# A change to a kernel

A Trainium2 kernel in raw Bass. Each change is traced through the code before it is run; then its result is given, and at the end why.

## The kernel

This version passes the check below. Parts that the changes do not touch are left out, as marked.

~~~python
from contextlib import ExitStack, contextmanager
import numpy as np
import concourse.bass as bass
from concourse import mybir
from concourse.alu_op_type import AluOpType as ALU
F32 = mybir.dt.float32
I32 = mybir.dt.int32
U32 = mybir.dt.uint32
BF16 = mybir.dt.bfloat16
ACT = mybir.ActivationFunctionType
AX = mybir.AxisListType
ds = bass.ds
P = 128
N = 3125
F = 64
M = 32
NC = -(-N // P)
NP = NC * P
# ... lines 19 to 24 left out
EP = 4 * QE
T = EP // P
QT = T // 4
ST = BLK // P
PAD_NODE = N
ND5 = 5
HI = 25
XW = 126
LOW = 128
# ... lines 34 to 37 left out
PB = 8
# ... lines 39 to 43 left out
LN_EPS = 1e-5
assert ND * DB >= N and EP >= E and ND * DB <= NP
assert HI * LOW == NP and IT >= WIN + T2 - 1 and IT % P == 0 and CB % 2 == 0 and CB <= NB
class Steps:
    def __init__(self, eng, sem, base=0):
        self.eng, self.sem, self.base, self.n = eng, sem, base, 0
    def mark(self, ins):
        ins.then_inc(self.sem, 1)
        self.n += 1
    def do(self, ins):
        self.mark(ins)
        self.eng.wait_ge(self.sem, self.base + self.n)
class Phase:
    def __init__(self, nc, ctx, name):
        self.nc, self.ctx, self.name = nc, ctx, name
        self.sems = []
    def sb(self, name, shape, dt=F32):
        return self.ctx.enter_context(self.nc.sbuf_tensor(f"{self.name}_{name}", shape, dt))
    def ps(self, name, shape, dt=F32):
        return self.ctx.enter_context(self.nc.psum_tensor(f"{self.name}_{name}", shape, dt))
    def sem(self, name):
        self.sems.append(self.nc.alloc_semaphore(f"{self.name}_{name}"))
        return self.sems[-1]
# ... lines 67 to 71 left out
        ph = Phase(nc, ctx, name)
# ... lines 73 to 75 left out
def chunked(dram, lo=0, hi=NP):
# ... lines 77 to 79 left out
def row(vec):
    return vec.rearrange("(o n) -> o n", o=1)
# ... lines 82 to 121 left out
        cleared, loaded, projected = (ph.sem(n) for n in ("cleared", "loaded", "projected"))
        last_in, zeroed, got_rows, idx_ready, copied = (ph.sem(n) for n in ("last_in", "zeroed", "got_rows", "idx_ready", "copied"))
        stored, dv, po, first_ready, spread = (ph.sem(n) for n in ("stored", "dv", "po", "first_ready", "spread"))
# ... lines 125 to 286 left out
            s.do(dve.tensor_scalar(keep["last"][:, :], keep["last"][:, :], -1.0, None, ALU.add))
# ... lines 288 to 290 left out
            s.do(dve.tensor_tensor(bound_tile[:, 0, :], keep["first"][:, :], away[:, :], ALU.subtract))
            s.do(dve.tensor_tensor(bound_tile[:, 0, :], bound_tile[:, 0, :], has[:, :], ALU.mult))
            dve.tensor_tensor(keep["first_idx"][:, :], bound_tile[:, 0, :], away[:, :], ALU.add).then_inc(first_ready, 1)
def message_phase(nc, io, dram, keep):
    with phase(nc, "ms") as ph:
# ... lines 296 to 308 left out
        sums = [ph.sb(f"sums{u}", [ND5 * HI, 4 * PB, LOW]) for u in range(2)]
        fold = ph.sb("fold", [ND5 * HI, HI])
# ... lines 311 to 323 left out
        wz, weights, staged, generated, binned, evicted, folded = (ph.sem(n) for n in (
            "wz", "weights", "staged", "generated", "binned", "evicted", "folded"))
        multiplied, mm1, mm2, mm3, act1, act2, act3 = (ph.sem(n) for n in ("multiplied", "mm1", "mm2", "mm3", "act1", "act2", "act3"))
        scanned, turned, masked, turned_out = (ph.sem(n) for n in ("scanned", "turned", "masked", "turned_out"))
        out_st = [ph.sem(f"out_st{u}") for u in range(2)]
        dv, ds0, rows_turned, spread, added = (ph.sem(n) for n in ("dv", "ds0", "rows_turned", "spread", "added"))
        cont_st = [ph.sem(f"cont_st{u}") for u in range(2)]
        sums_st = [ph.sem(f"sums_st{u}") for u in range(2)]
        rows_in = [ph.sem(f"rows_in{u}") for u in range(2)]
        attr_in = [ph.sem(f"attr_in{u}") for u in range(2)]
        seq_in = [ph.sem(f"seq_in{u}") for u in range(2)]
        got = [[ph.sem(f"got{u}_{i}") for i in range(ST)] for u in range(2)]
# ... lines 336 to 346 left out
        def loop(eng, body):
            with eng.Fori(0, CB // 2) as it:
                body(it, True, False)
            for it in range(CB // 2, NB // 2):
                body(it, False, it == NB // 2 - 1)
        @block.sync
        def _(sp):
# ... lines 354 to 377 left out
            with sp.Fori(0, CB // 2):
                for u in range(2):
# ... lines 380 to 384 left out
                    n_out, first = sp.snap(banks), sp.snap(step)
# ... lines 386 to 402 left out
        def _(pool):
            turn = pool.alloc_register("block_turn")
# ... lines 405 to 407 left out
            def body(it):
                for u in range(2):
                    pool.reg_add(turn, turn, 1)
                    now = pool.snap(turn)
                    pool.wait_ge(wz, 1)
                    pool.wait_ge(staged, now)
                    pool.wait_ge(mm1, now)
                    for i in range(ST):
                        for q in range(4):
                            if q == 3 and type(it) is int and (it * 2 + u) * ST + i >= REAL:
                                continue
                            pool.indirect_dma_start(
                                got_s[u][:, i, q, :], None, dram["table_src"],
                                bass.IndirectOffsetOnAxis(st_src[u][:, i, q:q + 1].bitcast(U32), 0)).then_inc(got[u][i], 16)
# ... lines 422 to 426 left out
        def _(dve):
# ... lines 428 to 441 left out
            def stage(b, u):
                dve.tensor_copy(st_src[u][:, :, :].rearrange("p i q -> p q i"),
                                keep["src"][:, :].rearrange("p (q t) -> p q t", q=4)[:, :, ds(b * ST, ST)]).then_inc(staged, 1)
# ... lines 445 to 487 left out
            def body(it, counting, last):
# ... lines 489 to 511 left out
            s.do(dve.tensor_reduce(fold[:, :], keep["ident"][0:ND5 * HI, 0:ND5 * HI].rearrange("p (d h) -> p h d", h=HI), AX.X, ALU.add))
# ... lines 513 to 515 left out
        def _(pe):
# ... lines 517 to 524 left out
            def counts(b, k):
# ... lines 526 to 537 left out
            def body(it, counting, last):
# ... lines 539 to 573 left out
        def _(act):
# ... lines 575 to 578 left out
            def body(it):
# ... lines 580 to 607 left out
def norm_scratch(ph, mid=None, square=None):
    w = {k: ph.sb(f"ln_{k}", [P, NC]) for k in ("mean", "var", "dev", "rstd")}
    w["mid"] = ph.sb("ln_mid", [P, NC, F]) if mid is None else mid
    w["square"] = ph.sb("ln_square", [P, NC, F]) if square is None else square
    w["has_var"], w["has_dev"] = ph.sem("ln_has_var"), ph.sem("ln_has_dev")
    return w
def norm_vector(dve, s, w, k, x, out):
    s.do(dve.tensor_reduce(w["mean"][:, :], x, AX.X, ALU.add))
    s.do(dve.tensor_scalar(w["mean"][:, :], w["mean"][:, :], 1.0 / F, None, ALU.mult))
    s.do(dve.tensor_tensor(w["mid"][:, :, :], x, spread(w["mean"][:, :]), ALU.subtract))
    s.do(dve.tensor_tensor(w["square"][:, :, :], w["mid"][:, :, :], w["mid"][:, :, :], ALU.mult))
    s.do(dve.tensor_reduce(w["var"][:, :], w["square"][:, :, :], AX.X, ALU.add))
    dve.tensor_scalar(w["var"][:, :], w["var"][:, :], 1.0 / F, LN_EPS, ALU.mult, ALU.add).then_inc(w["has_var"], 1)
    dve.wait_ge(w["has_dev"], k)
    s.do(dve.reciprocal(w["rstd"][:, :], w["dev"][:, :]))
    s.mark(dve.tensor_tensor(out, w["mid"][:, :, :], spread(w["rstd"][:, :]), ALU.mult))
def norm_scalar(act, w, k):
    act.wait_ge(w["has_var"], k)
    act.activation(w["dev"][:, :], w["var"][:, :], ACT.Sqrt).then_inc(w["has_dev"], 1)
def node_phase(nc, io, dram, keep):
    with phase(nc, "nd") as ph:
# ... lines 629 to 635 left out
        catT = ph.sb("catT", [P, NP])
        w4, w4u = ph.sb("w4", [P, M]), ph.sb("w4u", [M, M])
        w5, w6 = ph.sb("w5", [M, M]), ph.sb("w6", [M + 1, F])
        u0, b4, b5 = ph.sb("u0", [M, 1]), ph.sb("b4", [M, 1]), ph.sb("b5", [M, 1])
        b4u = ph.sb("b4u", [M, 1])
        a4, a5 = ph.sb("a4", [M, NP]), ph.sb("a5", [M + 1, NP])
        res = ph.sb("res", [P, NC, F])
# ... lines 643 to 650 stand in the diff
        def _(sp):
            for q, e in enumerate(ends):
                sp.dma_start(edge_rows[:, q, :], dram["runs"][e:e + 1, :].to_broadcast([P, 2 * M])).then_inc(rows_in, 16)
# ... lines 654 to 656 left out
            sp.dma_start(w5[:, :], io["L0_gnn_W5"]).then_inc(loaded, 16)
            sp.dma_start(w6[0:M, :], io["L0_gnn_W6"]).then_inc(loaded, 16)
            sp.dma_start(w6[M:M + 1, :], row(io["L0_gnn_b6"])).then_inc(loaded, 16)
# ... lines 660 to 665 stand in the diff
                pool.indirect_dma_start(runs[:, c, :], None, dram["runs"],
                                        bass.IndirectOffsetOnAxis(keep["last_idx"][:, c:c + 1].bitcast(U32), 0)).then_inc(got, 16)
        @block.vector
        def _(dve):
            s = Steps(dve, dv)
            s.mark(dve.memset(a5[M:M + 1, :], 1.0))
            for q, e in enumerate(ends):
                s.do(dve.tensor_scalar(across[:, q, :], keep["first"][:, :], float(e), None, ALU.is_le))
                s.do(dve.scalar_tensor_tensor(across[:, q, :], keep["last"][:, :], float(e), across[:, q, :],
# ... lines 675 to 680 left out
            dve.wait_ge(rows_in, 48)
            dve.wait_ge(got, 16 * NC)
# ... lines 683 to 690 left out
            dve.tensor_tensor(cat[:, :, F + M:P], runs[:, :, M:2 * M], spread(has[:, :], M), ALU.mult).then_inc(joined, 1)
# ... lines 692 to 701 left out
        def _(pe):
# ... lines 703 to 708 left out
            def product(weight, of, rows_, m):
# ... lines 710 to 712 left out
                ins.then_inc(mm, 1)
            pe.wait_ge(copied, 2)
            product(w4[:, :], catT, P, M)
            pe.wait_ge(acted, 1)
            product(w5[:, :], a4, M, M)
            pe.wait_ge(acted, 2)
            for c in range(NC):
                ins = pe.matmul(pt[:, F * c:F * c + F], a5[:, P * c:P * c + P], w6[:, :], start=True, stop=True)
            ins.then_inc(mm, 1)
        @block.scalar
        def _(act):
            act.wait_ge(copied, 2)
            act.wait_ge(mm, 2)
            act.activation(a4[:, :], pt[0:M, 0:NP], ACT.Relu, bias=b4u[:, 0:1]).then_inc(acted, 1)
            act.wait_ge(dv, 1)
            act.wait_ge(mm, 3)
            act.activation(a5[0:M, :], pt[0:M, 0:NP], ACT.Relu, bias=b5[:, 0:1]).then_inc(acted, 1)
            norm_scalar(act, w, 1)
SW = 512
NG = -(-NC // 4)
BLOCKS = [(SW * b, min(SW, N - SW * b)) for b in range(-(-N // SW))]
PAIRS = [(2 * SW * b, min(2 * SW, N - 2 * SW * b)) for b in range(-(-N // (2 * SW)))]
NS = len(PAIRS)
GROUPS = [[(k, min(P, N - P * k)) for k in range(4 * g, min(4 * g + 4, NC))] for g in range(NG)]
HALVES = [(0, 3 * SW), (3 * SW, N)]
# ... lines 738 to 744 stand in the diff
        assert unroll % ring == 0 and unroll % buffers == 0 and unroll <= 4
        self.logs_d = dram["logs"].rearrange("(c p) s -> c p s", p=P)
        self.logs = [ph.sb(f"logs{k}", [P, NP]) for k in range(buffers)]
# ... lines 748 to 756 stand in the diff
        self.flat = self.pa[:, :, :].rearrange("p b n -> p (b n)")
        self.logs_in = [ph.sem(f"logs_in{k}") for k in range(buffers)]
        if counts:
            self.tiny = ph.sb("tiny", [P, 1])
            self.before = [ph.sb(f"before{u}", [P, NP]) for u in range(2)]
            self.prefix_d = dram["prefix"]
            self.counted, self.logged, self.evened = (ph.sem(n) for n in ("counted", "logged", "evened"))
            self.upto_in = [ph.sem(f"upto_in{k}") for k in range(buffers)]
            self.before_in = [ph.sem(f"before_in{u}") for u in range(2)]
            self.stored = [ph.sem(f"stored{k}") for k in range(buffers)]
        self.ready, self.peaked, self.negated, self.exped, self.turned_es, self.even, self.odd, self.weighed, self.summed = (
            ph.sem(n) for n in ("ready", "peaked", "negated", "exped", "turned_es", "even", "odd", "weighed", "summed"))
        self.folded = ph.sem("folded")
    def loop(self, eng, body):
        if self.counts:
            for c in range(NC):
                body(c, c)
            return
        turns = (NC - self.ahead) // self.unroll
        with eng.Fori(0, turns) as it:
            for i in range(self.unroll):
                body(it * self.unroll + i, i)
        for c in range(turns * self.unroll, NC):
            body(c, c)
    def has(self, c):
        return type(c) is not int or c < NC
    def load(self, sp):
# ... lines 784 to 796 left out
        def again(k):
            sp.reg_add(used, used, NS)
            sp.reg_add(done, done, 1)
            n_used, n_done = sp.snap(used), sp.snap(done)
            sp.wait_ge(self.ready, 1)
            sp.wait_ge(self.peaked, n_used)
            sp.dma_start(self.logs[k][:, 0:N], self.logs_d[n_done + (n - 1)]).then_inc(self.logs_in[k], 16)
        with sp.Fori(0, (NC - n) // n):
            for k in range(n):
                again(k)
# ... lines 807 to 813 stand in the diff
                pool.wait_ge(self.peaked, (c - self.buffers + 1) * NS)
                pool.wait_ge(self.stored[k], 16 * (c // self.buffers))
            pool.indirect_dma_start(self.logs[k][:, :], None, self.prefix_d,
                                    bass.IndirectOffsetOnAxis(upto[:, c:c + 1].bitcast(U32), 0)).then_inc(self.upto_in[k], 16)
            if c >= 2:
                pool.wait_ge(self.counted, c - 1)
            pool.indirect_dma_start(self.before[c % 2][:, :], None, self.prefix_d,
# ... lines 821 to 826 stand in the diff
        logs = self.logs[c % self.buffers]
        dve.tensor_tensor(logs[:, 0:N], logs[:, 0:N], self.before[c % 2][:, 0:N], ALU.subtract).then_inc(self.counted, 1)
    def scalar_logs(self, act, c):
        act.wait_ge(self.counted, c + 1)
        for lo, hi in HALVES:
            part = self.logs[c % self.buffers][:, lo:hi]
            act.activation(part, part, ACT.Ln, bias=self.tiny[:, 0:1], scale=float(np.e)).then_inc(self.logged, 1)
    def vector_logs(self, dve, c, h):
        dve.wait_ge(self.logged, c * 2 + h + 1)
        part = self.logs[c % self.buffers][:, HALVES[h][0]:HALVES[h][1]]
        dve.scalar_tensor_tensor(part, part, OFF, part, ALU.mult, ALU.min).then_inc(self.evened, 1)
    def turn(self, pe, ident, c, i, g):
        if g in (0, 3):
            pe.wait_ge(self.exped, c * 2 + (2 if g else 1))
# ... lines 841 to 843 left out
    def apply(self, pe, c, i, w):
        if w == 0:
            pe.wait_ge(self.summed, c + 1)
        if w == NG - 1:
            pe.reg_add(self.evens, self.evens, len(self.by_scalar))
            n = pe.snap(self.evens)
            pe.wait_ge(self.ready, 1)
            pe.wait_ge(self.even, n)
        elif w in self.by_vector:
# ... lines 853 to 855 left out
        for k, m in GROUPS[w]:
            lo = F * (k % 2)
# ... lines 858 to 861 left out
    def fold_sums(self, pe):
        pe.wait_ge(self.summed, NC + 1)
        for c in range(NC):
            ins = pe.matmul(self.flat[:, F * c:F * c + F], self.sums[:, P * c:P * c + P], self.fold[:, :], start=True, stop=True)
        ins.then_inc(self.folded, 1)
# ... lines 867 to 870 left out
    def scalar_even(self, act, c, g):
        act.wait_ge(self.turned_es, c * NG + g + 1)
        to, of = self.group(g)
# ... lines 874 to 887 left out
    def vector_peak(self, dve, c, i, b, scores, scored):
        xs, logs = self.xs[i % self.ring], self.logs[i % self.buffers]
        lo, m = PAIRS[b]
        if b == 0:
# ... lines 892 to 894 left out
            else:
# ... lines 896 to 898 left out
                dve.wait_ge(self.ready, 1)
                dve.wait_ge(self.logs_in[i % self.buffers], n_in)
        dve.reg_add(self.blocks, self.blocks, 1)
        n = dve.snap(self.blocks)
        dve.wait_ge(self.ready, 1)
        dve.wait_ge(scored, n)
        dve.tensor_tensor_reduce(xs[:, lo:lo + m], scores(b, lo, m), logs[:, lo:lo + m],
                                 1.0, -3e38, ALU.add, ALU.max, self.peaks[:, b:b + 1]).then_inc(self.peaked, 1)
    def vector_neg(self, dve, c, i):
        neg = self.neg[i % self.unroll]
        dve.wait_ge(self.peaked, (c + 1) * NS)
        dve.tensor_reduce(neg[:, :], self.peaks[:, :], AX.X, ALU.max).then_inc(self.dv, 1)
        dve.wait_ge(self.dv, c + 1)
        dve.tensor_scalar(neg[:, :], neg[:, :], -1e29, -1.0, ALU.max, ALU.mult).then_inc(self.negated, 1)
    def vector_odd(self, dve, c, g):
        dve.wait_ge(self.turned_es, c * NG + g + 1)
        to, of = self.group(g)
        dve.tensor_copy(to, of).then_inc(self.odd, 1)
    def vector_out(self, dve, c, i):
        dve.wait_ge(self.weighed, c + 1)
        dve.tensor_copy(self.sums[:, ds(c * P, P)], self.pa[:, 7, 0:P]).then_inc(self.summed, 1)
# ... lines 920 to 925 stand in the diff
        dve.wait_ge(self.exped, 2 * NC)
        s.do(dve.tensor_reduce(self.den[:, :], self.parts[:, :].rearrange("p (c h) -> p c h", h=2), AX.X, ALU.add))
        s.do(dve.tensor_scalar(self.den[:, :], self.den[:, :], 1e-30, None, ALU.max))
# ... lines 929 to 992 stand in the diff
                if b == 0:
                    pe.wait_ge(staged, c + 1)
                if not fresh:
                    pe.wait_ge(sm.peaked, c * NS + b - 1)
                lo, m = PAIRS[b]
                q = q_st[i % 3]
                ins = pe.matmul(pa[:, 2 * (b % 2), 0:min(m, SW)], q[0:F, :], kT[0:F, lo:lo + min(m, SW)],
                                start=True, stop=True, tile_position=(0, 0))
                if m > SW:
# ... lines 1002 to 1011 stand in the diff
                def turn(g):
                    sm.turn(pe, keep["ident"][:, :], c, i, g)
                def apply(g):
                    sm.apply(pe, c, i, g)
                turn(0)
                turn(1)
                turn(2)
                look(0)
# ... lines 1020 to 1025 stand in the diff
                turn(5)
                apply(3)
                turn(6)
                look(2)
                look(3)
# ... lines 1031 to 1053 stand in the diff
                    sm.vector_counts(dve, c)
                for c in range(2):
                    for hf in range(2):
# ... lines 1057 to 1071 stand in the diff
                def logs(hf):
                    if l == 0 and sm.has(c + 3):
                        sm.vector_logs(dve, c + 3, hf)
                sm.vector_odd(dve, c, 1)
# ... lines 1076 to 1078 left out
                logs(0)
                sm.vector_odd(dve, c, 5)
                peak(2)
                peak(3)
# ... lines 1083 to 1126 stand in the diff
                sm.scalar_even(act, c, 2)
                if sm.has(c + 3):
                    act.wait_ge(scored, (c + 1) * NS)
                    stage(c + 3, i + 3)
                if sm.has(c + 1):
                    sm.scalar_exp(act, c + 1, i + 1, 0)
                sm.scalar_even(act, c, 4)
# ... lines 1134 to 1143 stand in the diff
SB = 8
TB = 4 * SB
HB = QT // SB
SBLK = SB * P
RING = 3
TURN = 2 * RING
assert HB % TURN == 1 and HB > TURN
assert NC <= TB and HB % 2 == 1 and HB * SB == QT and 2 * H16 == M
def sheaf_tables_phase(nc, io, dram, keep):
    with phase(nc, "st") as ph:
# ... lines 1154 to 1158 left out
        root = ph.sb("root", [P, NC])
        heads = ph.sb("heads", [P, M])
        pt = ph.ps("pt", [P, 7 * 512])
        zero, loaded, turned, copied, mm, rooted, dv, stored, spread = (ph.sem(n) for n in (
# ... lines 1163 to 1166 left out
        def _(sp):
# ... lines 1168 to 1172 left out
            for d in range(D4):
                lo = H16 * d
# ... lines 1175 to 1207 left out
            dve.tensor_copy(mix[:, 2 * H16:2 * H16 + F], keep["ident"][0:F, 0:F])
            s.do(dve.tensor_reduce(same[:, :], keep["ident"][0:F, 0:F].rearrange("p (d f) -> p f d", d=D4), AX.X, ALU.add))
# ... lines 1210 to 1225 left out
def sheaf_phase(nc, io, dram, keep):
    with phase(nc, "sh") as ph:
# ... lines 1228 to 1250 left out
        run = [[ph.sb(f"run{k}_{h}", [P, 512]) for h in range(2)] for k in range(2)]
# ... lines 1252 to 1261 left out
        got = [ph.sem(f"got{r}") for r in range(RING)]
        seq_in = [ph.sem(f"seq_in{u}") for u in range(2)]
        rows_in = [ph.sem(f"rows_in{u}") for u in range(2)]
# ... lines 1265 to 1270 left out
        def loop(eng, body):
            body(1, 0)
            with eng.Fori(0, HB // TURN - 1) as it:
                for c in range(2, TURN + 2):
                    body(c, it)
            for c in range(2, TURN + 2):
                body(c, HB // TURN - 1)
# ... lines 1278 to 1281 left out
        def ring(c, it):
# ... lines 1283 to 1291 left out
        def _(sp):
# ... lines 1293 to 1298 left out
            def load(b, at, c):
                u, r = c % 2, c % RING
                for k in range(4):
                    of = dram["cont"][k:k + 1, ds(at, SBLK)]
# ... lines 1303 to 1330 left out
        def _(pool):
            turn = pool.alloc_register("sheaf_turn")
            pool.reg_mov(turn, 0)
            def body(c, it):
# ... lines 1335 to 1337 left out
                now = pool.snap(turn)
# ... lines 1339 to 1350 left out
        def _(dve):
            dve.memset(w2[:, :], 0.0).then_inc(zero, 1)
            def stage(b, u):
                dve.tensor_copy(st_src[u][:, :, :].rearrange("p i k -> p k i"),
                                keep["src"][:, :].rearrange("p (k t) -> p k t", k=4)[:, :, ds(b * SB, SB)]).then_inc(staged, 1)
# ... lines 1356 to 1382 left out
            def messages(n, r, s, middle=lambda: None, between=lambda: None):
                dve.wait_ge(filled, n * 5 + 5)
                columns = basis[:, :, :, :, :].rearrange("p m k u r -> p (m k) u r")
# ... lines 1386 to 1539 left out
        def _(act):
# ... lines 1541 to 1544 left out
            def sources(c, it):
                r, turns = ring(c, it)
                act.wait_ge(got[r], gathered(number(c, it)) or turns * 512 + 512)
                act.activation(zin[:, :, :], got_s[r][:, :, 0:M], ACT.Copy).then_inc(zined, 1)
            def roots(n):
# ... lines 1550 to 1579 left out
            def body(c, it):
                n, last = number(c, it), number(c - 1, it)
                roots(n)
                if not is_block(n, HB):
                    sources(c + 1, it)
                if not is_block(n, 1):
                    sums_out(last, (0, 1))
                if not is_block(n, HB):
                    hide(number(c + 1, it))
                    entries_out(number(c + 1, it))
                if not is_block(n, 1):
                    sums_out(last, (2, 3))
                    store(last)
# ... lines 1593 to 1596 left out
def sheaf_node_phase(nc, io, dram, keep):
    with phase(nc, "sn") as ph:
        agg = ph.sb("agg", [P, NC, F])
# ... lines 1600 to 1604 left out
        loaded, got, dv, lowered, grew, tanhed = (ph.sem(n) for n in ("loaded", "got", "dv", "lowered", "grew", "tanhed"))
# ... lines 1606 to 1621 left out
                s.do(dve.tensor_scalar(across[:, q, :], keep["first"][:, :], float(e), None, ALU.is_le))
                s.do(dve.scalar_tensor_tensor(across[:, q, :], keep["last"][:, :], float(e), across[:, q, :], ALU.is_gt, ALU.mult))
# ... lines 1624 to 1652 left out
def attention_phase(nc, io, dram, keep, out):
    with phase(nc, "at") as ph:
# ... lines 1655 to 1661 left out
        res = ph.sb("res", [P, NC, F])
        w = norm_scratch(ph)
        sm = Softmax(nc, ph, dram, "a", ring=4, buffers=2, unroll=4, ahead=3, by_scalar=tuple(range(NG)), by_vector=())
        fT = sm.esT[0:F, :, :].rearrange("p k n -> p (k n)")
        sm.dv = ph.sem("peak_steps")
        v, pa, flat = sm.v, sm.pa, sm.flat
        (loaded, turned, copied, mm, low_made, scored, dv, joined, back, normed, done) = (ph.sem(n) for n in (
            "loaded", "turned", "copied", "mm", "low_made", "scored", "dv", "joined", "back", "normed", "done"))
# ... lines 1670 to 1682 left out
        def _(pe):
# ... lines 1684 to 1698 left out
            def body(c, i):
                for g in (0, 1, 2):
                    sm.turn(pe, keep["ident"][:, :], c, i, g)
                for g in (3, 4, 5, 6):
                    sm.apply(pe, c, i, g - 3)
                    sm.turn(pe, keep["ident"][:, :], c, i, g)
                for g in (4, 5, 6):
                    sm.apply(pe, c, i, g)
# ... lines 1707 to 1717 left out
        def _(dve):
# ... lines 1719 to 1728 left out
            def prepare(c, i, b):
                xs = sm.xs[i % 4]
                lo, m = PAIRS[b]
# ... lines 1732 to 1742 left out
            def body(c, i):
                if not sm.has(c + 2):
                    return
                dve.wait_ge(sm.turned_es, c * NG + 1)
                for b in range(NS):
                    prepare(c + 2, i + 2, b)
                    if b:
                        peak(c + 2, i + 2, b - 1)
                peak(c + 2, i + 2, NS - 1)
                sm.vector_neg(dve, c + 2, i + 2)
# ... lines 1753 to 1767 left out
        def _(act):
# ... lines 1769 to 1773 left out
            def body(c, i):
                for g in (0, 1, 2):
                    sm.scalar_even(act, c, g)
                if sm.has(c + 1):
                    sm.scalar_exp(act, c + 1, i + 1, 0)
                for g in (3, 4, 5, 6):
                    sm.scalar_even(act, c, g)
                if sm.has(c + 1):
                    sm.scalar_exp(act, c + 1, i + 1, 1)
                sm.scalar_out(act, c)
            sm.loop(act, body)
            norm_scalar(act, w, 1)
def program(nc, io, out):
    def scratch(name, shape, dt=F32):
        return nc.dram_tensor(name, shape, dt, kind="Internal").ap()
    dram = {
        "table_src": scratch("table_src", (NP, M)), "table_dst": scratch("table_dst", (NP, M)),
        "prefix": scratch("prefix", ((IT + 1) * ND5, NP)), "runs": scratch("runs", (EP, 2 * M)),
        "src_tiles": scratch("src_tiles", (T, P), I32),
        "logs": scratch("logs", (NP, N)),
        "sheaf_src": scratch("sheaf_src", (NP, WS)),
# ... lines 1795 to 1797 left out
    with ExitStack() as ctx:
        def sb(name, shape, dt=F32):
            return ctx.enter_context(nc.sbuf_tensor(name, shape, dt))
        keep = {n: sb(n, [P, NC]) for n in ("nid", "first", "last", "degree", "out_deg")}
# ... lines 1802 to 1804 left out
        keep["ident"] = sb("ident", [P, P])
        keep["x"] = sb("x", [P, NC, F])
        keep["upto"], keep["upto_before"] = sb("upto", [P, NC], I32), sb("upto_before", [P, NC], I32)
        with ExitStack() as ctx:
# ... lines 1809 to 1816 stand in the diff
        with ExitStack() as ctx:
            keep["src_tab"], keep["dst_tab"] = sb("src_tab", [P, NC, WS]), sb("dst_tab", [P, NC, M])
            keep["dis"] = sb("dis", [P, NC])
# ... lines 1820 to 1825 left out
def kernel(**inputs):
# ... lines 1827 to 1833 left out
    of = np.full(EP, PAD_NODE, src.dtype)
# ... lines 1835 to 1855 left out
    io = {k: nc.dram_tensor(f"in_{k}", v.shape, mybir.dt.from_np(v.dtype), kind="ExternalInput").ap()
          for k, v in arrays.items()}
# ... lines 1858 to 1861 left out
~~~

## The check

Each version is built for the chip and then run in the instruction-level simulator with its race detector on. The run must end, and the outputs must be finite and agree with the reference within bounds. A version can fail by a data race, a semaphore race, a deadlock, NaN or inf, wrong values, a read of memory that it has not written, or a refusal by the build. The simulator fills memory that was never written with NaN and refuses most reads of bytes that still belong to an earlier tile.

## Change 1, to the kernel above

~~~diff
--- before.py
+++ after.py
@@ -643,8 +643,8 @@
         w = norm_scratch(ph)
         pt = ph.ps("pt", [P, 7 * 512])
         pu = ph.ps("pu", [P, 512])
-        loaded, got, joined, turned, copied, mm, acted, dv, rows_in = (ph.sem(n) for n in (
-            "loaded", "got", "joined", "turned", "copied", "mm", "acted", "dv", "rows_in"))
+        loaded, got, joined, turned, copied, mm, acted, dv, rows_in, weighted = (ph.sem(n) for n in (
+            "loaded", "got", "joined", "turned", "copied", "mm", "acted", "dv", "rows_in", "weighted"))
         block = ph.block()
         ends = [QE * (q + 1) - 1 for q in range(3)]
         @block.sync
@@ -660,6 +660,8 @@
             sp.dma_start(u0[:, :], column(io["L0_gnn_u"][0, :])).then_inc(loaded, 16)
             sp.dma_start(b4[:, :], column(io["L0_gnn_b4"])).then_inc(loaded, 16)
             sp.dma_start(b5[:, :], column(io["L0_gnn_b5"])).then_inc(loaded, 16)
+            load_conv_weights(sp, io, keep["conv"][0], 0, weighted)
+            sp.wait_ge(weighted, 16 * CONV_LOADS)
         @block.gpsimd
         def _(pool):
             for c in range(NC):
@@ -738,7 +740,7 @@
 AUG = F + 1
 assert NG == 7 and NS == 4
 class Softmax:
-    def __init__(self, nc, ph, dram, l, ring, buffers, unroll, ahead, counts=False, by_scalar=(0, 2, 4, 6), by_vector=(1, 3, 5)):
+    def __init__(self, nc, ph, dram, l, ring, buffers, unroll, ahead, counts=False, by_scalar=(0, 2, 4, 6), by_vector=(1, 3, 5), whole=True):
         self.l, self.ring, self.buffers, self.unroll, self.ahead, self.counts = l, ring, buffers, unroll, ahead, counts
         self.by_scalar, self.by_vector = by_scalar, by_vector
         assert sorted(by_scalar + by_vector) == list(range(NG)) and by_scalar[-1] == NG - 1
@@ -748,9 +750,11 @@
         self.xs = [ph.sb(f"xs{u}", [P, N]) for u in range(ring)]
         self.esT = ph.sb("esT", [P, NC, P])
         self.v = ph.sb("v", [P, NC, F])
-        self.sums = ph.sb("sums", [P, NP])
+        self.sums = ph.sb("sums", [P, NP if whole else ring * P])
         self.fold = ph.sb("fold", [P, F])
-        self.parts, self.den = ph.sb("parts", [P, 2 * NC]), ph.sb("den", [P, NC])
+        self.parts = ph.sb("parts", [P, 2 * NC])
+        if whole:
+            self.den = ph.sb("den_all", [P, NC])
         self.peaks = ph.sb("peaks", [P, NS])
         self.neg = [ph.sb(f"neg{u}", [P, 1]) for u in range(unroll)]
         self.pa = ph.ps("pa", [P, 8, SW])
@@ -807,7 +811,7 @@
         for c in range((NC - n) // n * n, NC):
             if c + n < NC:
                 again(c % n)
-    def pool_counts(self, pool, upto, before):
+    def pool_counts(self, pool, upto, before, after):
         def gather(c):
             k = c % self.buffers
             if c >= self.buffers:
@@ -821,6 +825,7 @@
                                     bass.IndirectOffsetOnAxis(before[:, c:c + 1].bitcast(U32), 0)).then_inc(self.before_in[c % 2], 16)
         for c in range(NC):
             gather(c)
+            after(c)
     def vector_counts(self, dve, c):
         dve.wait_ge(self.upto_in[c % self.buffers], 16 * (c // self.buffers + 1))
         dve.wait_ge(self.before_in[c % 2], 16 * (c // 2 + 1))
@@ -920,6 +925,10 @@
     def scalar_out(self, act, c):
         act.wait_ge(self.weighed, c + 1)
         act.activation(self.sums[:, ds(c * P, P)], self.pa[:, 7, 0:P], ACT.Copy).then_inc(self.summed, 1)
+    def vector_sums(self, dve, c, i):
+        lo = P * (i % self.ring)
+        dve.wait_ge(self.weighed, c + 1)
+        dve.tensor_copy(self.sums[:, lo:lo + P], self.pa[:, 7, 0:P]).then_inc(self.summed, 1)
     def vector_fold(self, dve, ident):
         dve.tensor_tensor(self.fold[:, :], ident[:, 0:F], ident[:, F:P], ALU.add)
     def vector_mean(self, dve, s, out):
@@ -929,64 +938,124 @@
         s.do(dve.reciprocal(self.den[:, :], self.den[:, :]))
         dve.wait_ge(self.folded, 1)
         s.mark(dve.tensor_tensor(out, self.flat[:, 0:NC * F].rearrange("p (c f) -> p c f", f=F), spread(self.den[:, :]), ALU.mult))
+def conv_weights(ctx, nc, k):
+    def sb(name, shape):
+        return ctx.enter_context(nc.sbuf_tensor(f"conv{k}_{name}", shape, F32))
+    return {"q": sb("wq", [AUG, 2 * F]), "k": sb("wk", [AUG, F]), "vs": sb("wvs", [AUG, 2 * F]),
+            "gain": sb("gain", [P, F]), "offset": sb("offset", [P, F])}
+CONV_LOADS = 12
+def load_conv_weights(sp, io, w, l, weighted):
+    if l == 0:
+        W = {k: io[f"L1_gnn_W{k}0"] for k in "qkvs"}
+        B = {k: io[f"L1_gnn_b{k}0"] for k in "qkvs"}
+        g_d, b_d = io["L1_gnn_ln0_g"], io["L1_gnn_ln0_b"]
+    else:
+        W = {k: io[f"L1_gnn_W{k}"][l - 1] for k in "qkvs"}
+        B = {k: io[f"L1_gnn_b{k}"][l - 1, :] for k in "qkvs"}
+        g_d, b_d = io["L1_gnn_ln_g"][l - 1, :], io["L1_gnn_ln_b"][l - 1, :]
+    for to, columns in ((w["k"], "k"), (w["q"], "qq"), (w["vs"], "vs")):
+        for n, of in enumerate(columns):
+            sp.dma_start(to[0:F, F * n:F * n + F], W[of]).then_inc(weighted, 16)
+            sp.dma_start(to[F:AUG, F * n:F * n + F], row(B[of])).then_inc(weighted, 16)
+    sp.dma_start(w["gain"][:, :], row(g_d).to_broadcast([P, F])).then_inc(weighted, 16)
+    sp.dma_start(w["offset"][:, :], row(b_d).to_broadcast([P, F])).then_inc(weighted, 16)
 def conv_phase(nc, io, dram, keep, l):
     with phase(nc, f"c{l}") as ph:
+        weights = keep["conv"][l % 2]
         kT, qT = ph.sb("kT", [P, NP]), ph.sb("qT", [P, NP])
-        wq, wk, wvs = ph.sb("wq", [P, 2 * F]), ph.sb("wk", [P, 2 * F]), ph.sb("wvs", [P, 2 * F])
         q_st = [ph.sb(f"q_st{u}", [P, P]) for u in range(3)]
         res = ph.sb("res", [P, NC, F])
-        gain, offset = ph.sb("gain", [P, F]), ph.sb("offset", [P, F])
-        sm = Softmax(nc, ph, dram, l, ring=3, buffers=3, unroll=3, ahead=2, counts=(l == 0))
-        mid, square, agg = (t[:, 0:NC * F].rearrange("p (c f) -> p c f", f=F) for t in sm.xs)
-        w = norm_scratch(ph, mid, square)
+        sm = Softmax(nc, ph, dram, l, ring=3, buffers=3, unroll=3, ahead=2, counts=(l == 0), whole=False)
+        joined = [ph.sb(f"joined{u}", [P, F]) for u in range(2)]
+        den, stats, moments = ph.sb("den", [P, 1]), ph.sb("stats", [P, 6]), ph.sb("moments", [P, 2])
+        rstd = ph.sb("rstd", [P, 1])
         sm.dv = ph.sem("peak_steps")
         v, pa, flat = sm.v, sm.pa, sm.flat
         hT = sm.esT[:, :, :].rearrange("p k n -> p (k n)")
-        (blank, loaded, turned, copied, mm, acted, staged, scored, dv) = (ph.sem(n) for n in (
-            "blank", "loaded", "turned", "copied", "mm", "acted", "staged", "scored", "dv"))
+        (blank, weighted, turned, flipped_even, flipped_odd, q_made, k_made, vs_made, q_out, k_even, k_odd, vs_out, staged, scored,
+         dv, spread_known, rooted) = (ph.sem(n) for n in (
+             "blank", "weighted", "turned", "flipped_even", "flipped_odd", "q_made", "k_made", "vs_made", "q_out", "k_even", "k_odd",
+             "vs_out", "staged", "scored", "dv", "spread_known", "rooted"))
         block = ph.block()
-        if l == 0:
-            W = {k: io[f"L1_gnn_W{k}0"] for k in "qkvs"}
-            B = {k: io[f"L1_gnn_b{k}0"] for k in "qkvs"}
-            g_d, b_d = io["L1_gnn_ln0_g"], io["L1_gnn_ln0_b"]
-        else:
-            W = {k: io[f"L1_gnn_W{k}"][l - 1] for k in "qkvs"}
-            B = {k: io[f"L1_gnn_b{k}"][l - 1, :] for k in "qkvs"}
-            g_d, b_d = io["L1_gnn_ln_g"][l - 1, :], io["L1_gnn_ln_b"][l - 1, :]
         h = keep["x"] if l == 0 else keep["h"]
+        NORMS = 2 if l == 3 else 1
+        BANKS = [(SW * b, min(SW, NP - SW * b)) for b in range(NG)]
+        Q_BANK = {0: 7, 1: 4, 2: 5, 3: 6, 4: 7, 5: 4, 6: 5}
+        VS_BANK = (6, 7, 4, 5, 6, 7, 4)
+        def loop(eng, body):
+            if l == 0:
+                for c in range(NC):
+                    body(c, c, c - 1)
+                return
+            body(0, 0, -1)
+            turns = (NC - 3) // 3
+            with eng.Fori(0, turns) as it:
+                for i in range(1, 4):
+                    body(it * 3 + i, i, it * 3 + (i - 1))
+            for c in range(3 * turns + 1, NC):
+                body(c, c, c - 1)
         @block.sync
         def _(sp):
-            sp.wait_ge(blank, 1)
-            for to, pair in ((wq, "qq"), (wk, "kk"), (wvs, "vs")):
-                for lo, of in zip((0, F), pair):
-                    sp.dma_start(to[0:F, lo:lo + F], W[of]).then_inc(loaded, 16)
-                    sp.dma_start(to[F:AUG, lo:lo + F], row(B[of])).then_inc(loaded, 16)
-            sp.dma_start(gain[:, :], row(g_d).to_broadcast([P, F])).then_inc(loaded, 16)
-            sp.dma_start(offset[:, :], row(b_d).to_broadcast([P, F])).then_inc(loaded, 16)
+            if l < 3:
+                load_conv_weights(sp, io, keep["conv"][(l + 1) % 2], l + 1, weighted)
             sm.load(sp)
+            if l < 3:
+                sp.wait_ge(weighted, 16 * CONV_LOADS)
         @block.gpsimd
         def _(pool):
+            pool.memset(hT[F:AUG, :], 1.0).then_inc(blank, 1)
+            def root(n):
+                pool.wait_ge(spread_known, n)
+                pool.tensor_scalar(rstd[:, :], moments[:, 1:2], LN_EPS, -0.5, ALU.add, ALU.pow).then_inc(rooted, 1)
             if l == 0:
-                sm.pool_counts(pool, keep["upto"], keep["upto_before"])
+                sm.pool_counts(pool, keep["upto"], keep["upto_before"], lambda c: root(c - 5) if c > 5 else None)
+                for n in range(NC - 5, NC + 1):
+                    root(n)
+            else:
+                turn = pool.alloc_register(f"roots{l}")
+                pool.reg_mov(turn, 0)
+                with pool.Fori(0, NC * NORMS):
+                    pool.reg_add(turn, turn, 1)
+                    now = pool.snap(turn)
+                    pool.wait_ge(blank, 1)
+                    root(now)
         @block.tensor
         def _(pe):
-            for c in range(NC):
-                ins = pe.transpose(flat[0:F, P * c:P * c + P], h[:, c, :], keep["ident"][:, :])
-            ins.then_inc(turned, 1)
-            pe.wait_ge(loaded, 16 * 14)
-            pe.wait_ge(copied, 1)
-            for n, weight in enumerate((wq, wk)):
-                if n:
-                    pe.wait_ge(acted, n)
-                for k in range(0, NP, SW):
-                    m = min(SW, NP - k)
-                    ins = pe.matmul(flat[:, k:k + m], weight[:, :], hT[:, k:k + m], start=True, stop=True)
-                ins.then_inc(mm, 1)
-            pe.wait_ge(acted, 2)
-            for c in range(NC):
-                ins = pe.matmul(flat[:, P * c:P * c + P], hT[:, P * c:P * c + P], wvs[:, :], start=True, stop=True)
-            ins.then_inc(mm, 1)
-            pe.wait_ge(copied, 2)
+            for g in range(NG):
+                for k, m in GROUPS[g]:
+                    ins = pe.transpose(flat[0:F, P * k:P * k + P], h[:, k, :], keep["ident"][:, :])
+                ins.then_inc(turned, 1)
+            def flipped(g):
+                pe.wait_ge(flipped_odd if g % 2 else flipped_even, g // 2 + 1)
+            def q_product(g):
+                lo, m = BANKS[g]
+                pe.matmul(pa[:, Q_BANK[g], 0:m], weights["q"][:, :], hT[0:AUG, lo:lo + m], start=True, stop=True).then_inc(q_made, 1)
+            def more_q(g):
+                if g in (1, 3):
+                    pe.wait_ge(k_even, 3 if g == 1 else 4)
+                elif g == 2:
+                    pe.wait_ge(k_odd, 3)
+                else:
+                    pe.wait_ge(q_out, {4: 1, 5: 2, 6: 3}[g])
+                q_product(g)
+            def vs_product(g):
+                if g < 4:
+                    pe.wait_ge(q_out, g + 4)
+                else:
+                    pe.wait_ge(vs_out, g - 3)
+                for j, (k, m) in enumerate(GROUPS[g]):
+                    ins = pe.matmul(pa[:, VS_BANK[g], P * j:P * j + P], hT[0:AUG, P * k:P * k + P], weights["vs"][:, :],
+                                    start=True, stop=True)
+                ins.then_inc(vs_made, 1)
+            pe.wait_ge(blank, 1)
+            flipped(0)
+            q_product(0)
+            for g in range(NG):
+                lo, m = BANKS[g]
+                half = F * (g % 2)
+                flipped(g)
+                pe.matmul(pa[half:half + F, g, 0:m], weights["k"][:, :], hT[0:AUG, lo:lo + m], start=True, stop=True,
+                          tile_position=(0, half)).then_inc(k_made, 1)
             pe.sem_inc(sm.summed, 1)
             sm.tensor_counter(pe)
             def scores(c, i, b, fresh=False):
@@ -1002,10 +1071,36 @@
                     ins = pe.matmul(pa[:, 2 * (b % 2) + 1, 0:m - SW], q[F:P, :], kT[F:P, lo + SW:lo + m],
                                     start=True, stop=True, tile_position=(F, 0))
                 ins.then_inc(scored, 1)
-            for c in range(2):
-                for b in range(NS):
-                    scores(c, c, b, fresh=(c == 0 and b < 2))
-            def body(c, i):
+            def first(b):
+                pe.wait_ge(k_even, b + 1)
+                pe.wait_ge(k_odd, min(b + 1, 3))
+                scores(0, 0, b, fresh=(b < 2))
+            first(0)
+            pe.wait_ge(k_even, 2)
+            first(1)
+            more_q(1)
+            more_q(2)
+            first(2)
+            more_q(3)
+            first(3)
+            more_q(4)
+            scores(1, 1, 0)
+            more_q(5)
+            more_q(6)
+            scores(1, 1, 1)
+            vs_product(0)
+            vs_product(1)
+            scores(1, 1, 2)
+            vs_product(2)
+            vs_product(3)
+            scores(1, 1, 3)
+            for g in (4, 5, 6):
+                vs_product(g)
+            pe.wait_ge(vs_out, NG)
+            def fold(c, i):
+                lo = P + F * (i % 3)
+                pe.matmul(pa[:, 7, lo:lo + F], sm.sums[:, P * (i % 3):P * (i % 3) + P], sm.fold[:, :], start=True, stop=True).then_inc(sm.folded, 1)
+            def body(c, i, last):
                 def look(b):
                     if sm.has(c + 2):
                         scores(c + 2, i + 2, b)
@@ -1020,6 +1115,8 @@
                 look(1)
                 apply(0)
                 apply(1)
+                if i:
+                    fold(last, i - 1)
                 turn(3)
                 turn(4)
                 apply(2)
@@ -1031,23 +1128,23 @@
                 apply(4)
                 apply(5)
                 apply(6)
-            sm.loop(pe, body)
-            sm.fold_sums(pe)
+            loop(pe, body)
+            pe.wait_ge(sm.summed, NC + 1)
+            fold(NC - 1, NC - 1)
         @block.vector
         def _(dve):
-            for t in (wq, wk, wvs):
-                ins = dve.memset(t[F:P, :], 0.0)
-            ins.then_inc(blank, 1)
-            dve.memset(hT[F:P, :], 1.0)
             if l == 0:
                 dve.memset(sm.tiny[:, :], 1e-18)
             sm.vector_fold(dve, keep["ident"])
-            dve.wait_ge(turned, 1)
-            dve.tensor_copy(hT[0:F, :], flat[0:F, 0:NP]).then_inc(copied, 1)
-            dve.wait_ge(mm, 3)
-            vs = flat[:, 0:NC * P].rearrange("p (c f) -> p c f", f=P)
-            dve.tensor_copy(v[:, :, :], vs[:, :, 0:F]).then_inc(sm.ready, 1)
-            dve.tensor_copy(res[:, :, :], vs[:, :, F:P]).then_inc(copied, 1)
+            dve.sem_inc(sm.ready, 1)
+            for g in (1, 3, 5):
+                lo, m = BANKS[g]
+                dve.wait_ge(turned, g + 1)
+                dve.tensor_copy(hT[0:F, lo:lo + m], pa[0:F, g, 0:m]).then_inc(flipped_odd, 1)
+            for g in (1, 3, 5):
+                lo, m = BANKS[g]
+                dve.wait_ge(k_made, g + 1)
+                dve.tensor_copy(kT[F:P, lo:lo + m], pa[F:P, g, 0:m]).then_inc(k_odd, 1)
             sm.vector_counters(dve)
             if l == 0:
                 for c in range(3):
@@ -1057,15 +1154,63 @@
                         sm.vector_logs(dve, c, hf)
             def of_pair(b, lo, m):
                 return flat[:, 2 * SW * (b % 2):2 * SW * (b % 2) + m]
-            for c in range(2):
-                for b in range(NS):
-                    sm.vector_peak(dve, c, c, b, of_pair, scored)
-                sm.vector_neg(dve, c, c)
+            def values(g):
+                k, n = GROUPS[g][0][0], len(GROUPS[g])
+                vs = pa[:, VS_BANK[g], 0:P * n].rearrange("p (c f) -> p c f", f=P)
+                dve.wait_ge(vs_made, g + 1)
+                dve.tensor_copy(v[:, k:k + n, :], vs[:, :, 0:F])
+                if l:
+                    dve.tensor_tensor(res[:, k:k + n, :], vs[:, :, F:P], h[:, k:k + n, :], ALU.add).then_inc(vs_out, 1)
+                else:
+                    dve.tensor_copy(res[:, k:k + n, :], vs[:, :, F:P]).then_inc(vs_out, 1)
+            for b in range(NS):
+                sm.vector_peak(dve, 0, 0, b, of_pair, scored)
+            sm.vector_neg(dve, 0, 0)
+            sm.vector_peak(dve, 1, 1, 0, of_pair, scored)
+            sm.vector_peak(dve, 1, 1, 1, of_pair, scored)
+            values(0)
+            values(1)
+            sm.vector_peak(dve, 1, 1, 2, of_pair, scored)
+            values(2)
+            values(3)
+            sm.vector_peak(dve, 1, 1, 3, of_pair, scored)
+            sm.vector_neg(dve, 1, 1)
+            for g in (4, 5, 6):
+                values(g)
             if l == 0:
                 sm.vector_counts(dve, 3)
                 for hf in range(2):
                     sm.vector_logs(dve, 2, hf)
-            def body(c, i):
+            def moments_of(s, x, n):
+                s.do(dve.bn_stats(stats[:, :], x))
+                dve.bn_aggr(moments[:, :], stats[:, :]).then_inc(spread_known, 1)
+                dve.wait_ge(spread_known, n)
+            PER = 9 if l == 3 else 7
+            def finish(c, i):
+                s = Steps(dve, dv, c * PER)
+                a, b = (t[:, :] for t in joined)
+                lo = P + F * (i % 3)
+                def chunk(t):
+                    return t[:, ds(c, 1), :].rearrange("p o f -> p (o f)")
+                dve.wait_ge(sm.ready, 1)
+                dve.wait_ge(sm.exped, c * 2 + 2)
+                s.do(dve.tensor_scalar(den[:, :], sm.parts[:, ds(c * 2, 1)], sm.parts[:, ds(c * 2 + 1, 1)], 1e-30, ALU.add, ALU.max))
+                s.do(dve.reciprocal(den[:, :], den[:, :]))
+                dve.wait_ge(sm.folded, c + 1)
+                s.do(dve.scalar_tensor_tensor(a, pa[:, 7, lo:lo + F], den[:, 0:1], chunk(res), ALU.mult, ALU.add))
+                moments_of(s, a, c * NORMS + 1)
+                s.do(dve.scalar_tensor_tensor(b, a, moments[:, 0:1], weights["gain"][:, :], ALU.subtract, ALU.mult))
+                dve.wait_ge(rooted, c * NORMS + 1)
+                s.do(dve.scalar_tensor_tensor(a, b, rstd[:, 0:1], weights["offset"][:, :], ALU.mult, ALU.add))
+                if l < 3:
+                    s.do(dve.tensor_scalar(chunk(keep["h"]), a, 0.0, None, ALU.max))
+                else:
+                    s.do(dve.scalar_tensor_tensor(b, a, 0.0, chunk(keep["x"]), ALU.max, ALU.add))
+                    moments_of(s, b, c * NORMS + 2)
+                    dve.wait_ge(rooted, c * NORMS + 2)
+                    s.do(dve.tensor_scalar(chunk(keep["x"]), b, moments[:, 0:1], rstd[:, 0:1], ALU.subtract, ALU.mult))
+                assert s.n == PER
+            def body(c, i, last):
                 def peak(b):
                     if sm.has(c + 2):
                         sm.vector_peak(dve, c + 2, i + 2, b, of_pair, scored)
@@ -1083,44 +1228,43 @@
                 if sm.has(c + 2):
                     sm.vector_neg(dve, c + 2, i + 2)
                 logs(1)
-                sm.vector_out(dve, c, i)
+                if i:
+                    finish(last, i - 1)
+                sm.vector_sums(dve, c, i)
                 if l == 0 and sm.has(c + 4):
                     sm.vector_counts(dve, c + 4)
-            sm.loop(dve, body)
-            s = Steps(dve, dv)
-            sm.vector_mean(dve, s, agg)
-            dve.wait_ge(dv, s.n)
-            s.do(dve.tensor_tensor(res[:, :, :], res[:, :, :], agg, ALU.add))
-            if l:
-                s.do(dve.tensor_tensor(res[:, :, :], res[:, :, :], h[:, :, :], ALU.add))
-            norm_vector(dve, s, w, 1, res[:, :, :], agg)
-            dve.wait_ge(dv, s.n)
-            def per_feature(vec):
-                return vec[:, :].rearrange("p (o f) -> p o f", o=1).to_broadcast([P, NC, F])
-            dve.wait_ge(loaded, 16 * 14)
-            s.do(dve.tensor_tensor(agg, agg, per_feature(gain), ALU.mult))
-            s.do(dve.tensor_tensor(agg, agg, per_feature(offset), ALU.add))
-            s.do(dve.tensor_scalar(keep["h"][:, :, :], agg, 0.0, None, ALU.max))
-            if l == 3:
-                s.do(dve.tensor_tensor(res[:, :, :], keep["x"][:, :, :], keep["h"][:, :, :], ALU.add))
-                norm_vector(dve, s, w, 2, res[:, :, :], keep["x"][:, :, :])
+            loop(dve, body)
+            finish(NC - 1, NC - 1)
         @block.scalar
         def _(act):
-            act.wait_ge(mm, 1)
-            act.activation(qT[:, :], flat[:, 0:NP], ACT.Copy, scale=float(F) ** -0.5).then_inc(acted, 1)
-            act.wait_ge(mm, 2)
-            act.activation(kT[:, :], flat[:, 0:NP], ACT.Copy).then_inc(acted, 1)
-            act.wait_ge(acted, 1)
+            for g in (0, 2, 4, 6):
+                lo, m = BANKS[g]
+                act.wait_ge(turned, g + 1)
+                act.activation(hT[0:F, lo:lo + m], pa[0:F, g, 0:m], ACT.Copy).then_inc(flipped_even, 1)
+            def q_rows(g):
+                lo, m = BANKS[g]
+                act.wait_ge(q_made, g + 1)
+                act.activation(qT[:, lo:lo + m], pa[:, Q_BANK[g], 0:m], ACT.Copy, scale=float(F) ** -0.5).then_inc(q_out, 1)
             def stage(c, i):
                 act.activation(q_st[i % 3][:, :], qT[:, ds(c * P, P)], ACT.Copy).then_inc(staged, 1)
-            for c in range(3):
-                stage(c, c)
+            q_rows(0)
+            act.wait_ge(q_out, 1)
+            stage(0, 0)
+            for g in (0, 2, 4, 6):
+                lo, m = BANKS[g]
+                act.wait_ge(k_made, g + 1)
+                act.activation(kT[0:F, lo:lo + m], pa[0:F, g, 0:m], ACT.Copy).then_inc(k_even, 1)
+            stage(1, 1)
+            stage(2, 2)
             if l == 0:
                 for c in range(3):
                     sm.scalar_logs(act, c)
+            for g in range(1, NG):
+                q_rows(g)
+            act.wait_ge(q_out, NG)
             for hf in range(2):
                 sm.scalar_exp(act, 0, 0, hf)
-            def body(c, i):
+            def body(c, i, last):
                 sm.scalar_even(act, c, 0)
                 if l == 0 and sm.has(c + 3):
                     sm.scalar_logs(act, c + 3)
@@ -1134,10 +1278,7 @@
                 sm.scalar_even(act, c, 6)
                 if sm.has(c + 1):
                     sm.scalar_exp(act, c + 1, i + 1, 1)
-            sm.loop(act, body)
-            norm_scalar(act, w, 1)
-            if l == 3:
-                norm_scalar(act, w, 2)
+            loop(act, body)
 D4 = 4
 H16 = F // D4
 WS = 2 * H16 + F
@@ -1809,8 +1950,9 @@
             keep["cell"], keep["low"] = sb("cell", [P, IT, 2], BF16), sb("low", [P, IT, 2], BF16)
             setup_phase(nc, io, dram, keep)
             message_phase(nc, io, dram, keep)
-        node_phase(nc, io, dram, keep)
         with ExitStack() as ctx:
+            keep["conv"] = [conv_weights(ctx, nc, k) for k in range(2)]
+            node_phase(nc, io, dram, keep)
             keep["h"] = sb("h", [P, NC, F])
             for l in range(4):
                 conv_phase(nc, io, dram, keep, l)
~~~

### Trace

1. The hunks in order.
- Node phase: new semaphore `weighted`; sync loads `keep["conv"][0]` and waits `16 * CONV_LOADS`.
- Softmax: `whole=False` shrinks `sums` to ring*128 = 384 columns and drops `den`; `pool_counts` gains `after`; `vector_sums` is new.
- Conv weights: two resident sets in SBUF. A phase uses `conv[l % 2]` while `conv[(l+1) % 2]` is loaded.
- Conv prologue: per-bank transposes, q/k/vs products through banks 0..7, with new semaphores.
- PE body: `fold` into bank 7 between `apply(1)` and `turn(3)`.
- DVE: `values`, and a per-chunk `finish`, which replaces the final whole-tensor normalisation.
- Pool: memset of hT row 64, and `root`, which computes rstd.
- ACT: per-bank evacuations; `norm_scalar` is gone.
- Program: `conv` is allocated before `node_phase`.

2. Weights. `load_conv_weights` issues 2 transfers for k, 4 for qq, 4 for vs and 2 for gain and offset, which is 12 = `CONV_LOADS`. Each buffer has 65 rows: W fills 0..63 and the bias fills row 64. The products use `hT[0:AUG, ...]`, 65 rows as well, so no zero padding is needed and the removed memset has no reader left. The set for l=0 is awaited in the node phase and the set for l+1 before sync leaves phase l. Layer l=1 loads conv[0] while conv[1] is in use: no overlap.

3. Do the prologue banks collide? Transpose g writes bank g; ACT evacuates 0, 2, 4, 6 and DVE 1, 3, 5. `flipped(g)` waits g//2+1 on the right counter before k rewrites bank g. q0 uses bank 7. q1 in bank 4 waits `k_even` 3 (k4 out); q2 in bank 5 waits `k_odd` 3; q3 in bank 6 waits `k_even` 4; q4, q5, q6 in banks 7, 4, 5 wait `q_out` 1, 2, 3, the earlier tenants q0, q1, q2. vs0..3 in 6, 7, 4, 5 wait `q_out` 4..7, the evacuations of q3..q6; vs4..6 in 6, 7, 4 wait `vs_out` 1..3. Every tenant is out before the next arrives.

4. Do the first scores see whole operands? `first(b)` waits `k_even` b+1 and `k_odd` min(b+1, 3), so pair b's two kT halves are evacuated. Pair 3 is 53 columns and uses only even bank 6. The odd half reads `kT[F:P]`, written from `pa[F:P, g]` by k products at column tile 64. qT chunk 0..2 lies inside q bank 0, awaited through `q_out` 1. hT row 64 comes from the Pool memset, awaited through `blank`.

5. Can the prologue deadlock? ACT's `q_rows(6)` needs `more_q(6)`, which follows `scores(1, 1, 0)`, which waits `peaked` 3. DVE reaches peak 2 after its logs, which need the first two of ACT's three `scalar_logs`; these precede `q_rows(1)`. `scores(1, 1, 2)` waits `peaked` 5, reached before `values(0)`. DVE's `values(0)` needs vs0, whose `q_out` 4 comes from ACT with no wait on exp. No cycle.

6. Does `root` on Pool deadlock with the gathers at l=0? `root(1)` follows `gather(6)`, which needs `peaked` 16 (chunks 0..3), `counted` 5 and the store of chunk 3. DVE body(1) does peak(3) of chunk 3 before `finish(0)`; body(0) has already done counts 4 and logs 3. So gather(6) goes, root(1) runs, and `finish(0)` gets `rooted` 1. The same offsets hold for n: root(n+1) after gather(n+6). The tail gives roots 20..25, making 25.

7. Step and loop counts. `finish` marks den, reciprocal, a, bn_stats, b, a, h: 7, and 9 at l=3; both match PER. The loop has (25-3)//3 = 7 turns, covering c = 1..21, then 22..24; the largest symbolic c+3 is 24. In a turn c mod 3 equals i mod 3, so the `sums` slot and the fold column agree. fold(c-1) follows `apply(0)`, which waits `summed` c+1: the initial PE increment plus chunks 0..c-1. The slot is therefore filled, and finish(c-3) has awaited fold(c-3) before `vector_sums(c)` rewrites its slot.

8. Is fold safe in bank 7? The PE order in body(c) is `apply(0)`, `apply(1)`, `fold(last, i - 1)`, `turn(3)`, `turn(4)`, `apply(2)` ... `apply(6)`. The matmul lines of `apply` (858 to 861) are left out. But `vector_sums` copies only `self.pa[:, 7, 0:P]` once after `weighed`, `lo = F * (k % 2)` picks a partition half, and `self.fold` adds just two halves. So the 25 chunks k must be summed in bank 7, columns 0:128, as two accumulation groups, open from apply(0) to apply(6).

9. Now `fold` issues `pe.matmul(pa[:, 7, lo:lo + F], ..., start=True, stop=True)` with lo = 128 + 64*(i%3), on all 128 partitions. The Trainium skill's PSUM page states that a matmul with first_mm clears the written bits of the whole 2 KiB bank in every quadrant it writes, whatever columns it addresses. At c=1, groups 0 and 1 (chunks k = 0..7) have already accumulated in columns 0:128. fold(0) clears their bits. apply(2), first matmul k=8 on partitions 0..63 and k=9 on 64..127, finds the bits clear and overwrites. Chunks 0..7 vanish from the weighted sum.

10. Could something make this harmless? Disjoint columns do not, since the clear is bank-wide. apply(2) with its own start would still drop groups 0 and 1. Chunk 0 escapes because `if i:` skips fold in body(0); chunks 1..24 each lose up to 1024 of about 3125 source nodes, while `den` from `sm.parts` still counts all of them. The page says no error is raised. Values stay finite, and layer norm does not restore the missing terms.

11. A second question on bank 7: who else is there when `finish(last)` reads `pa[:, 7, lo:lo + F]`? DVE waits `folded` c only, after peak(3) of c+2. PE goes from look(3) to apply(4), (5), (6), writing bank 7 in the same quadrants. apply(4) and (6) wait on ACT copies, apply(5) on an odd copy that DVE made before peak(2). Nothing orders these writes with the read. Columns are disjoint, so no bytes race, but the PSUM page calls it a bank collision if they overlap in time. Overlap depends on the schedule.

12. Remaining places. `parts` is awaited through `exped` 2c+2. `rstd` and `moments` alternate by `spread_known` and `rooted`. `h` chunks are overwritten only after transposes and `values` have used them. esT takes exp transposes after `vs_out` NG. These close.

13. Weighing. Certain on every schedule: fold's start in the middle of bank 7's accumulation discards groups 0 and 1 of each chunk from 1 on. Possible: the bank collision of step 11, which a bank-level detector would report earlier. The forecast is finite but wrong values, with the bank conflict second.

Verdict before the run: it gives wrong values (chance of passing: 13 in 100).

### Result

The version was refused by the build.

~~~text
AssertionError: tensor_scalar on nc.gpsimd: op0=add and op1=pow must each be one of bypass, add, subtract, mult, max, min, is_equal, is_gt, is_ge, is_le, is_lt, the Pool engine's TENSOR_SCALAR op set (neuron-cc: NCC_IXCG966 "Instruction engine check failed (Pool)"; a bit-vector op pair is a Vector-engine-only form there, NCC_IBIR766). not_equal and the bit-vector ops run on nc.vector.tensor_scalar; divide, pow, mod and abs_max on neither engine's tensor_scalar
  line 1011, in _: sm.pool_counts(pool, keep["upto"], keep["upto_before"], lambda c: root(c - 5) if c > 5 else None)
  line 828, in pool_counts: after(c)
  line 1011, in <lambda>: sm.pool_counts(pool, keep["upto"], keep["upto_before"], lambda c: root(c - 5) if c > 5 else None)
  line 1009, in root: pool.tensor_scalar(rstd[:, :], moments[:, 1:2], LN_EPS, -0.5, ALU.add, ALU.pow).then_inc(rooted, 1)
~~~

## Trying a fix

No step of the trace found the refusal. `root` gives `pool.tensor_scalar` the pair `ALU.add`, `ALU.pow`; the message lists the Pool set without `pow` and says neither engine's `tensor_scalar` takes it, so moving the line to the Vector engine cannot help. The change set it off by replacing `norm_scalar` with `root`; one line serves all layers. A repair is Sqrt on the Scalar engine, then `reciprocal`. Placed after `scalar_exp` of c+1, the root follows every evacuation that `finish(last, i - 1)` depends on. Steps 9 and 11 stand behind the refusal: `fold` starts inside bank 7's likely accumulation, and its read meets later `apply` writes. Both need `fold` before `apply(0)`, and its read awaited there, so that read moves ahead of `vector_odd(dve, c, 1)`.

~~~diff
--- before.py
+++ after.py
@@ -812,5 +812,5 @@
             if c + n < NC:
                 again(c % n)
-    def pool_counts(self, pool, upto, before, after):
+    def pool_counts(self, pool, upto, before):
         def gather(c):
             k = c % self.buffers
@@ -826,5 +826,4 @@
         for c in range(NC):
             gather(c)
-            after(c)
     def vector_counts(self, dve, c):
         dve.wait_ge(self.upto_in[c % self.buffers], 16 * (c // self.buffers + 1))
@@ -969,5 +968,5 @@
         joined = [ph.sb(f"joined{u}", [P, F]) for u in range(2)]
         den, stats, moments = ph.sb("den", [P, 1]), ph.sb("stats", [P, 6]), ph.sb("moments", [P, 2])
-        rstd = ph.sb("rstd", [P, 1])
+        rstd, dev, eps = ph.sb("rstd", [P, 1]), ph.sb("dev", [P, 1]), ph.sb("eps", [P, 1])
         sm.dv = ph.sem("peak_steps")
         v, pa, flat = sm.v, sm.pa, sm.flat
@@ -980,4 +979,5 @@
         h = keep["x"] if l == 0 else keep["h"]
         NORMS = 2 if l == 3 else 1
+        PER = 11 if l == 3 else 8
         BANKS = [(SW * b, min(SW, NP - SW * b)) for b in range(NG)]
         Q_BANK = {0: 7, 1: 4, 2: 5, 3: 6, 4: 7, 5: 4, 6: 5}
@@ -1005,19 +1005,6 @@
         def _(pool):
             pool.memset(hT[F:AUG, :], 1.0).then_inc(blank, 1)
-            def root(n):
-                pool.wait_ge(spread_known, n)
-                pool.tensor_scalar(rstd[:, :], moments[:, 1:2], LN_EPS, -0.5, ALU.add, ALU.pow).then_inc(rooted, 1)
             if l == 0:
-                sm.pool_counts(pool, keep["upto"], keep["upto_before"], lambda c: root(c - 5) if c > 5 else None)
-                for n in range(NC - 5, NC + 1):
-                    root(n)
-            else:
-                turn = pool.alloc_register(f"roots{l}")
-                pool.reg_mov(turn, 0)
-                with pool.Fori(0, NC * NORMS):
-                    pool.reg_add(turn, turn, 1)
-                    now = pool.snap(turn)
-                    pool.wait_ge(blank, 1)
-                    root(now)
+                sm.pool_counts(pool, keep["upto"], keep["upto_before"])
         @block.tensor
         def _(pe):
@@ -1114,8 +1101,10 @@
                 look(0)
                 look(1)
+                if i:
+                    pe.wait_ge(sm.summed, c + 1)
+                    fold(last, i - 1)
+                    pe.wait_ge(dv, last * PER + 3)
                 apply(0)
                 apply(1)
-                if i:
-                    fold(last, i - 1)
                 turn(3)
                 turn(4)
@@ -1136,4 +1125,5 @@
             if l == 0:
                 dve.memset(sm.tiny[:, :], 1e-18)
+            dve.memset(eps[:, :], LN_EPS)
             sm.vector_fold(dve, keep["ident"])
             dve.sem_inc(sm.ready, 1)
@@ -1186,11 +1176,8 @@
                 dve.bn_aggr(moments[:, :], stats[:, :]).then_inc(spread_known, 1)
                 dve.wait_ge(spread_known, n)
-            PER = 9 if l == 3 else 7
-            def finish(c, i):
+            def weigh(c, i):
                 s = Steps(dve, dv, c * PER)
-                a, b = (t[:, :] for t in joined)
                 lo = P + F * (i % 3)
-                def chunk(t):
-                    return t[:, ds(c, 1), :].rearrange("p o f -> p (o f)")
+                own = res[:, ds(c, 1), :].rearrange("p o f -> p (o f)")
                 dve.wait_ge(sm.ready, 1)
                 dve.wait_ge(sm.exped, c * 2 + 2)
@@ -1198,8 +1185,15 @@
                 s.do(dve.reciprocal(den[:, :], den[:, :]))
                 dve.wait_ge(sm.folded, c + 1)
-                s.do(dve.scalar_tensor_tensor(a, pa[:, 7, lo:lo + F], den[:, 0:1], chunk(res), ALU.mult, ALU.add))
+                s.do(dve.scalar_tensor_tensor(joined[0][:, :], pa[:, 7, lo:lo + F], den[:, 0:1], own, ALU.mult, ALU.add))
+                assert s.n == 3
+            def finish(c, i):
+                s = Steps(dve, dv, c * PER + 3)
+                a, b = (t[:, :] for t in joined)
+                def chunk(t):
+                    return t[:, ds(c, 1), :].rearrange("p o f -> p (o f)")
                 moments_of(s, a, c * NORMS + 1)
                 s.do(dve.scalar_tensor_tensor(b, a, moments[:, 0:1], weights["gain"][:, :], ALU.subtract, ALU.mult))
                 dve.wait_ge(rooted, c * NORMS + 1)
+                s.do(dve.reciprocal(rstd[:, :], dev[:, :]))
                 s.do(dve.scalar_tensor_tensor(a, b, rstd[:, 0:1], weights["offset"][:, :], ALU.mult, ALU.add))
                 if l < 3:
@@ -1209,6 +1203,7 @@
                     moments_of(s, b, c * NORMS + 2)
                     dve.wait_ge(rooted, c * NORMS + 2)
+                    s.do(dve.reciprocal(rstd[:, :], dev[:, :]))
                     s.do(dve.tensor_scalar(chunk(keep["x"]), b, moments[:, 0:1], rstd[:, 0:1], ALU.subtract, ALU.mult))
-                assert s.n == PER
+                assert s.n == PER - 3
             def body(c, i, last):
                 def peak(b):
@@ -1218,4 +1213,6 @@
                     if l == 0 and sm.has(c + 3):
                         sm.vector_logs(dve, c + 3, hf)
+                if i:
+                    weigh(last, i - 1)
                 sm.vector_odd(dve, c, 1)
                 peak(0)
@@ -1235,4 +1232,5 @@
                     sm.vector_counts(dve, c + 4)
             loop(dve, body)
+            weigh(NC - 1, NC - 1)
             finish(NC - 1, NC - 1)
         @block.scalar
@@ -1265,4 +1263,8 @@
             for hf in range(2):
                 sm.scalar_exp(act, 0, 0, hf)
+            def roots(c):
+                for n in range(NORMS):
+                    act.wait_ge(spread_known, c * NORMS + (n + 1))
+                    act.activation(dev[:, :], moments[:, 1:2], ACT.Sqrt, bias=eps[:, 0:1]).then_inc(rooted, 1)
             def body(c, i, last):
                 sm.scalar_even(act, c, 0)
@@ -1279,5 +1281,8 @@
                 if sm.has(c + 1):
                     sm.scalar_exp(act, c + 1, i + 1, 1)
+                if i:
+                    roots(last)
             loop(act, body)
+            roots(NC - 1)
 D4 = 4
 H16 = F // D4
~~~

Sqrt, `reciprocal` and a bias tile are forms the passing kernel already uses. `PER` becomes 8, or 11 at l=3, split as 3 steps in `weigh` and the rest in `finish`. `fold` now runs while bank 7 holds no open sum, and `apply(0)` waits for its reader. The new waits look acyclic: `weigh` needs only `turn(0)` to `look(1)`, which rest on the previous body. Left-out waits and other faults in the long prologue remain the main risk. Chance of passing: 58 in 100.

The patched version passed the check.

The run confirms that `ACT.Sqrt` with `dve.reciprocal` cures the refusal. The patched version was not run on a chip. Neither the move of `fold` nor `pe.wait_ge(dv, last * PER + 3)` was tested alone; the move rests on a guess about the left-out `apply` lines ("likely accumulation"). Given up are the root on Pool, and the freedom of `apply` to go on before the folded sums are read: PE now waits for that read before `apply(0)`. The try says that both faults need `fold` before `apply(0)`, which is too strict. After `apply(6)`, `fold` would also start outside the sum, and the read in `finish(last, i - 1)` would come before the `vector_sums` that the next `apply(0)` awaits. Nor is it shown that the read meets `apply` writes: as step 11 says, that depends on the schedule.

## Why change 1 failed

The operation set belongs to the instruction on its engine, and here the build checked it as the instruction in `root` was made; counts and schedule do not enter. The rule comes from the message. Before the change, `norm_vector` scaled and offset the variance with `ALU.mult, ALU.add` on `dve`, `norm_scalar` applied `ACT.Sqrt`, and `dve.reciprocal` gave `rstd`, so no power operation was needed.

The trace in hindsight. Step 6 is where the fault was missed. It counted the waits and turns of `root` but never asked whether the instruction inside is allowed, and step 12 closed `rstd` and `moments` on `spread_known` and `rooted` alone. The line with `ALU.add, ALU.pow` was printed in the diff, the only `pow` there.

Steps 8 to 11 name other faults, `fold` in bank 7. The build refused the version before any value was computed, so they were not run, and the forecast of step 13 and the verdict, finite but wrong values, were false. Step 9 stated the first as fact and step 13 called it certain on every schedule, although the `apply` matmul lines, with their flags, are left out; likely was as far as the print went. The patched version has neither in that form: `fold` comes before `apply(0)`, which waits until `weigh` has read the folded columns. Its pass does not show that either fault would have failed the check.

To carry over. When a change gives an engine a new arithmetic instruction, check each operation code against that instruction's set on that engine before tracing its semaphores. Here the waits of `root` were traced, while `pow` is refused in `tensor_scalar` on Pool and on the Vector engine alike.
